# A change to a kernel

A Trainium2 kernel in raw Bass. Each change is traced through the code before it is run; then its result is given, and at the end why.

## The inputs

From the reference program:

~~~python
kernel_name = 'mk_adaln_ffn_d2_seqx_r2_0e5e32'
~~~

The reference program's inputs, by name, type and shape:

~~~text
x: float32 [32, 128, 1024]
itok_B_1_198: int32 [32]
itok_B_0_6: int32 [32]
L0_cond_weights: float32 [200, 128, 128]
L0_ffn_gate_w: float32 [64, 1024]
L0_ffn_wg: float32 [64, 1024, 384]
L0_ffn_wu: float32 [64, 1024, 384]
L0_ffn_wd: float32 [64, 384, 1024]
L1_cond_W: float32 [1024, 1024]
L1_cond_A: float32 [8, 16, 1024]
L1_cond_Bm: float32 [8, 1024, 16]
L1_cond_scalings: float32 [8]
L1_ffn_base_w: float32 [1024, 1024]
L1_ffn_base_b: float32 [1024]
L1_ffn_router_w: float32 [8, 1024]
L1_ffn_router_b: float32 [8]
L1_ffn_lora_A: float32 [8, 1024, 16]
L1_ffn_lora_B: float32 [8, 16, 1024]
~~~

## The kernel

This version passes the check below. Parts that the changes do not touch are left out, as marked.

~~~python
from contextlib import ExitStack
import concourse.bass as bass
from concourse import mybir
F32 = mybir.dt.float32
F32R = mybir.dt.float32r
BF16 = mybir.dt.bfloat16
I32 = mybir.dt.int32
ALU = mybir.AluOpType
ACT = mybir.ActivationFunctionType
AX_X = mybir.AxisListType.X
P = 128
NB = 32
D = 1024
E = 64
I = 384
CAP = 256
TOK = NB * P
NA = 8
R = 16
NX = D + NA + NA * R
CG = [(0, 392), (392, 784), (784, NX)]
MW = NX + 2 * R
XA = [784, NX + R]
ORD = [8, 0, 1, 2, 3, 4, 5, 6, 7]
UN = 1536
# ... lines 26 to 35 left out
        self.eng, self.sem, self.n = eng, sem, 0
# ... lines 37 to 42 left out
def adaln_ffn_kernel(nc, x, cond, adap, w0, gate_w, wg, wu, wd, W, A, Bm, scal,
                     base_w, base_b, router_w, router_b, lora_A, lora_B, out):
# ... lines 45 to 47 left out
    yd = nc.dram_tensor("yd", (TOK + P, D), F32, kind="Internal").ap()
    yd4 = yd.rearrange("t (f s) -> (t f) s", f=4)
    wdr = nc.dram_tensor("wdr", (TOK + P, E), F32, kind="Internal").ap()
    acc = nc.dram_tensor("accd", (TOK + P, D), F32, kind="Internal").ap()
    tab = nc.dram_tensor("tabd", (E * NB + 1, P), F32, kind="Internal").ap()
    tab_v = tab[0:E * NB, :].rearrange("(e i) t -> i e t", i=NB)
    atd = nc.dram_tensor("atd", (NA * P, 2 * P), F32, kind="Internal").ap()
    m8d = nc.dram_tensor("m8d", (3 * P, NX), F32, kind="Internal").ap()
    with ExitStack() as ctx:
        def sb(name, shape, dt, stack=None):
            return (stack or ctx).enter_context(nc.sbuf_tensor(name, shape, dt))
        def sem(name):
            return ctx.enter_context(nc.semaphore(name))
        ps = ctx.enter_context(nc.psum_tensor("ps", [P, 8, 512], F32))
        def bank(b, a=0, z=512, p=P):
            return ps[0:p, b, a:z]
# ... lines 64 to 78 left out
        laR = sb("laR", [P, 8, NA, R], F32)
        bmR = sb("bmR", [P, 8, NA, R], F32)
        moe = ExitStack()
        raw = sb("raw", [P, NRAW, UN], F32, moe)
        rt0 = ExitStack()
        wall = sb("wall", [P, 16, P], F32, rt0)
        yrow = sb("yrow", [P, NY, D], F32, rt0)
        rt0.close()
        hH = sb("hH", [P, 3, CAP], F32R, moe)
        hL = sb("hL", [P, 3, CAP], F32R, moe)
        ot = sb("ot", [P, 2, D], F32, moe)
        Wg = sb("Wg", [P, 2, 2, E], F32, moe)
        tokf = sb("tokf", [P, 4, 2], F32, moe)
        tq = sb("tq", [P, 4, 4, 2], F32, moe)
        idx4 = sb("idx4", [P, 4, 8], I32, moe)
        gu = sb("gu", [P, 2, CAP], F32, moe)
        sil = sb("sil", [P, CAP], F32, moe)
        prod = sb("prod", [P, CAP], F32, moe)
        G = sb("G", [P, 2, 2, P], F32, moe)
        Gj = sb("Gj", [P, 2, P], F32, moe)
        cnt = sb("cnt", [P, 2], F32, moe)
        yts = ExitStack()
        sb("ygap0", [P, 432], F32, yts)
        xkA = sb("xkA", [P, 1, D], F32, yts)
        sb("ygap1", [P, 80], F32, yts)
        yTH = sb("yTH", [P, 2, 8, 2 * P], F32R, yts)
        sb("ygap2", [P, 6 * UN - UN - 4096], F32, yts)
        xkB = sb("xkB", [P, 3, D], F32, yts)
        yTL = sb("yTL", [P, 2, 8, 2 * P], F32R, yts)
# ... lines 108 to 113 stand in the diff
        xt = sb("xt", [P, 4, D], F32, rt)
        gHL = sb("gHL", [P, 8, 2 * E], F32R, rt)
        lgt = sb("lgt", [P, 2, 2 * P], F32, rt)
        eye2 = sb("eye2", [P, E], F32, rt)
        gw = raw[0:E, 0, 0:D]
        gwp = raw[0:E, 1, 0:D]
        zrow = sb("zrow", [P, 256], F32, rt)
        macc = sb("macc", [P, NB + 1, E], BF16, rt)
        mask = sb("mask", [P, 4, E], BF16, rt)
        lgs = sb("lgs", [P, 4, E], F32, rt)
        top8 = sb("m8", [P, 4, 8], F32, rt)
        condi = sb("condi", [P, NB], I32, rt)
        adi = sb("adi", [P, NB], I32, rt)
        cidx = sb("cidx", [P, NB], I32, rt)
        pq = sb("pq", [P, 4], F32, rt)
        se = sb("se", [NB2, 2], F32, rt)
        srow = sb("srow", [NB2, CAP], F32, rt)
        c0s = sb("c0s", [NB2, P + 2], BF16, rt)
        oh1 = sb("oh1", [NB2, CAP], BF16, rt)
        oh = sb("oh", [NB2, CAP], BF16, rt)
        sb("rtgap", [P, 96], F32, rt)
        zz = sb("zz", [P, 4, E], F32, rt)
        zr = sb("zr", [P, 4, E], F32, rt)
        eb = sb("eb", [P, 4, E], F32, rt)
        wm = sb("wm", [P, 4, E], F32, rt)
        sm = sb("sm", [P, 4], F32, rt)
        rc = sb("rc", [P, 4], F32, rt)
        e32 = sb("e32", [P, 2, E], F32, rt)
        tacc = sb("tacc", [P, 2, 2 * E], F32, rt)
        tsum = sb("tsum", [P, 2, E], F32, rt)
        ct = sb("ct", [P, 4, P], F32, rt)
        cb = sb("cb", [P, 4, 2 * E], F32, rt)
        wy = sb("wy", [P, NB, E], F32, rt)
        rt.close()
        Xg = sb("Xg", [P, 2, 4, 256], F32, moe)
        XR = sb("XR", [P, 2, 4, 8, 32], F32, moe)
        XX = sb("XX", [P, 2, 8, 2 * CAP], F32R, moe)
        moe.close()
        x1 = sb("x1", [P, 6, D], F32)
        MH = sb("MH", [P, 8, MW], F32R)
        ML = sb("ML", [P, 8, MW], F32R)
# ... lines 155 to 160 stand in the diff
        BL = sb("BL", [P, 8, NX], F32R, pre)
        pre.close()
        def xin(i):
            n = i // 4
            if i % 4 < NS or n == NB // 4 - 1:
                return xt[:, i % 4, :]
            return (xkB, xkC, xkA)[n // 3][:, n % 3, :]
        ar, lb, arp = x1[:, 4, :], x1[:, 5, :], x1[:, 1, :]
        def xq(t):
            return (bmR if t % 2 else laR)[:, :, :, :].rearrange("p q a r -> p (q a r)")
        def wr(k):
            return x1[:, 2 + k % 2, :].rearrange("p (q d) -> p q d", q=8)
        xT = sb("xT", [P, 8, 8, P], F32R)
        m8 = sb("m8a", [P, 2, NX], F32R)
        lbH = sb("lbH", [P, D], F32R)
        lbL = sb("lbL", [P, D], F32R)
        bias = sb("bias", [P, D], F32)
        rb = sb("rb", [P, NA], F32)
        xas = sb("xas", [P, P], F32)
        xaS = sb("xaS", [P, P], F32R)
        lg2 = sb("lg2", [P, NA], F32)
# ... lines 182 to 186 left out
        e2 = sb("e2", [P, 2, NA], F32)
        g2 = sb("g2", [P, NA], F32)
        sm2 = sb("sm2", [P, 2], F32)
        gate = sb("gate", [P, NA], F32)
# ... lines 191 to 193 left out
        osb = sb("osb", [P, 3, D], F32)
# ... lines 195 to 202 left out
        d_small, d_bc, d_gw, d_la = sem("d_small"), sem("d_bc"), sem("d_gw"), sem("d_la")
# ... lines 204 to 209 left out
        d_wy = sem("d_wy")
        s_c0, s_oh, s_g0, s_rc = sem("s_c0"), sem("s_oh"), sem("s_g0"), sem("s_rc")
        s_lgc = sem("s_lgc")
        d_w = [sem(f"d_w{i}") for i in range(8)]
        WG = [(b, b + 1) for b in range(4)] + [(b, b + 7) for b in range(4, NB, 7)]
        wgroup = {b: g for g, (lo, hi) in enumerate(WG) for b in range(lo, hi)}
        s_pc, s_cst, s_cidx, s_dv, s_zr = sem("s_pc"), sem("s_cst"), sem("s_cidx"), sem("s_dv"), sem("s_zr")
        s_gt, s_gh, s_gl = sem("s_gt"), sem("s_gh"), sem("s_gl")
        s_Y, s_yr, s_yq, s_T, s_yh, s_yl = sem("s_Y"), sem("s_yr"), sem("s_yq"), sem("s_T"), sem("s_yh"), sem("s_yl")
        s_lt, s_lte, s_lg = sem("s_lt"), sem("s_lte"), sem("s_lg")
        s_z, s_e, s_wy, s_mask, s_cum = sem("s_z"), sem("s_e"), sem("s_wy"), sem("s_mask"), sem("s_cum")
        s_cte, s_cb, s_idx = sem("s_cte"), sem("s_cb"), sem("s_idx")
        d_raw = [sem(f"d_raw{i}") for i in range(NRAW)]
        s_H, s_L, s_up, s_dn = sem("s_H"), sem("s_L"), sem("s_up"), sem("s_dn")
        s_tq, s_f, s_c2, s_gs = sem("s_tq"), sem("s_f"), sem("s_c2"), sem("s_gs")
        s_hh, s_hl = sem("s_hh"), sem("s_hl")
        s_x0, s_h0 = sem("s_x0"), sem("s_h0")
        s_sl, s_hp, s_out, s_tok, s_wc = sem("s_sl"), sem("s_hp"), sem("s_out"), sem("s_tok"), sem("s_wc")
        d_g = [sem(f"d_g{i}") for i in range(2)]
        d_xg = [sem(f"d_xg{i}") for i in range(2)]
# ... lines 230 to 236 stand in the diff
        d_ab, d_bi = sem("d_ab"), sem("d_bi")
        d_x1 = [sem(f"d_x1{i}") for i in range(6)]
        d_xq = [sem(f"d_xq{i}") for i in range(2)]
        s_xr, s_arp = sem("s_xr"), sem("s_arp")
        d_o = [sem(f"d_o{i}") for i in range(3)]
        s_at, s_ath, s_atl, s_lbh, s_lbl = sem("s_at"), sem("s_ath"), sem("s_atl"), sem("s_lbh"), sem("s_lbl")
        s_xh, s_xl = sem("s_xh"), sem("s_xl")
        s_xa, s_xat, s_xah, s_xal = sem("s_xa"), sem("s_xat"), sem("s_xah"), sem("s_xal")
        d_at, d_m8, s_xc, s_k8 = sem("d_at"), sem("d_m8"), sem("s_xc"), sem("s_k8")
        d_ga = [sem(f"d_ga{i}") for i in range(2)]
        d_gm = [sem(f"d_gm{i}") for i in range(2)]
        s_mz, s_xz = sem("s_mz"), sem("s_xz")
        s_mm, s_z2, s_e2, s_mg, s_mt, s_mth, s_mtl = [sem(n) for n in ("s_mm", "s_z2", "s_e2", "s_mg", "s_mt", "s_mth", "s_mtl")]
        s_lo, s_fin, s_pb, s_pad = sem("s_lo"), sem("s_fin"), sem("s_pb"), sem("s_pad")
        units, pos = [], {}
        def stream(kinds, e):
            for k in kinds:
                pos[(k, e)] = len(units)
                units.append((k, e))
        for e in range(E):
            stream(["gA", "uA", "gB", "uB", "dA", "dB"] if e else ["gA", "gB", "uA", "uB", "dA", "dB"], e)
        def unit_src(n):
            k, e = units[n]
            h = 0 if k[1] == "A" else 1
            if k[0] == "d":
                return wd[e].rearrange("(j p) h -> p j h", p=P)[:, :, h * 512:(h + 1) * 512]
            v = (wg if k[0] == "g" else wu)[e].rearrange("(p k) i -> p k i", k=8)
            return v[:, 4 * h:4 * h + 4, :]
        def unit_dst(n):
            j = 3 if units[n][0][0] == "d" else 4
            return raw[:, n % NRAW, :].rearrange("p (j c) -> p j c", j=j)
        def wait_retired(eng, n):
            k, e = units[n]
            if k[0] == "d":
# ... lines 271 to 277 stand in the diff
        @block.sync
        def _(eng):
            def load_t(i):
                eng.dma_start(xin(i), x_r[i * P:(i + 1) * P, :]).then_inc(d_x[i % 4], 16)
            eng.dma_start(condi[:, :], bcast(cond, NB)).then_inc(d_small, 16)
            load_t(0)
            eng.dma_start(gw, gate_w).then_inc(d_gw, 16)
            load_t(1)
            eng.dma_start(adi[:, :], bcast(adap, NB)).then_inc(d_bc, 16)
            load_t(2)
            for a in range(NA):
                eng.dma_start(scp[R * a:R * a + R, :],
                              scal[a:a + 1].rearrange("(a n) -> a n", a=1).to_broadcast([R, 1])).then_inc(d_bc, 16)
            def load_unit(n):
                if n >= NRAW:
                    eng.wait_ge(s_L, n - NRAW + 1)
                if n < NRAW:
                    k = units[n][0]
                    v = (wg if k[0] == "g" else wu)[0].rearrange("(f a h j) i -> j h a f i", f=4, a=32, h=2)
                    f0 = 0 if k[1] == "A" else 2
# ... lines 298 to 326 left out
            for n in range(len(units)):
# ... lines 328 to 332 left out
                    eng.wait_ge(d_xg[1], 16)
                load_unit(n)
                if n == 1:
                    for k in range(KEEP):
                        store_kept(k)
                if n == NRAW + 1:
                    for k in range(KEEP, NB // 4):
                        store_kept(k)
                if n >= 100 and n % 4 == 0 and n < 100 + 4 * NA:
                    e = (n - 100) // 4
                    with nc.allow_non_contiguous_dma(reason="64-byte rows"):
                        eng.dma_start(laR[:, :, e, :],
                                      lora_A[e].rearrange("(q p) r -> p q r", p=P)).then_inc(d_la, 16)
                        eng.dma_start(bmR[:, :, e, :],
                                      Bm[e].rearrange("(q p) r -> p q r", p=P)).then_inc(d_la, 16)
            def load_w(k):
                with nc.allow_non_contiguous_dma(reason="128-byte runs"):
                    for f in range(4):
                        c = f * 256 + 32 * k
# ... lines 352 to 373 stand in the diff
                eng.wait_ge(s_ml, 1)
                for h in range(3):
                    eng.dma_start(m8d[h * P:(h + 1) * P, :], (ML if h == 1 else MH)[:, 7, 0:NX].bitcast(F32))\
                       .then_inc(d_m8, 16)
            def store_at():
                eng.wait_ge(s_atl, 2)
                for h, T in enumerate((MH, ML)):
                    eng.dma_start(atd[:, h * P:(h + 1) * P].rearrange("(a p) c -> p a c", p=P),
                                  T[:, 6, 0:D].rearrange("p (a c) -> p a c", a=NA).bitcast(F32)).then_inc(d_at, 16)
            store_m8()
            for k in range(2, 8):
                eng.wait_ge(s_wl, k)
                load_w(k)
                if k == 4:
                    store_at()
            def load_x(t):
                eng.dma_start(x1[:, t % 6, :], acc[t * P:(t + 1) * P, :]).then_inc(d_x1[t % 6], 16)
            eng.wait_ge(d_sc, 32 * E)
            load_x(0)
            load_x(1)
            eng.wait_ge(s_wl, 8)
# ... lines 395 to 404 left out
            eng.wait_ge(s_wl, 9)
            load_x(3)
            eng.wait_ge(s_m, 9)
            eng.dma_start(bias[:, :], bcast(base_b, D)).then_inc(d_bi, 16)
            eng.dma_start(rb[:, :], bcast(router_b, NA)).then_inc(d_bi, 16)
# ... lines 410 to 413 left out
            for t in range(4, NB + 6):
# ... lines 415 to 417 left out
                if t < NB:
                    eng.dma_start(x1[:, t % 6, :], acc[t * P:(t + 1) * P, :]).then_inc(d_x1[t % 6], 16)
# ... lines 420 to 422 left out
            for n, g in enumerate((2, 0, 1)):
                a, z = CG[g][0], min(CG[g][1], D)
# ... lines 425 to 429 left out
        def _(eng):
# ... lines 431 to 434 left out
            eng.affine_select(out=ident[:, :], in_=ident[:, :], compare_op=ALU.not_equal, fill=1.0,
                              base=0, pattern=[[-1, P]], channel_multiplier=1)
            eng.affine_select(out=tri[:, :], in_=tri[:, :], compare_op=ALU.is_ge, fill=0.0,
                              base=0, pattern=[[1, P]], channel_multiplier=-1)
            eng.iota(pf[:, :], [[0, 1]], base=0, channel_multiplier=1, allow_small_or_imprecise_dtypes=True)
            eng.iota(slot[:, :], [[P, 2]], base=0, channel_multiplier=1, allow_small_or_imprecise_dtypes=True)
            eng.iota(dum[:, :], [[0, 1]], base=TOK, channel_multiplier=1, allow_small_or_imprecise_dtypes=True)
            eng.iota(e32[:, :, :], [[0, 2], [NB, E]], base=0, channel_multiplier=0,
# ... lines 443 to 451 left out
            eng.affine_select(out=comp[:, :], in_=comp[:, :], compare_op=ALU.is_ge, fill=0.0,
                              base=-1, pattern=[[-1, P]], channel_multiplier=1)
            eng.iota(srow[:, :], [[1, CAP]], base=0, channel_multiplier=0,
# ... lines 455 to 538 left out
            eng.wait_ge(s_m, 9)
# ... lines 540 to 546 left out
            for t in range(NB):
                eng.wait_ge(d_x1[t % 6], 16 * (t // 6 + 1))
                eng.tensor_tensor(x1[:, t % 6, :], x1[:, t % 6, :], bias[:, :], ALU.add).then_inc(s_pb, 1)
# ... lines 550 to 553 left out
        def _(eng):
# ... lines 555 to 664 left out
            def up(e):
                eng.wait_ge(s_vl, 2 * e + 2)
                for b in range(3):
                    n = 3 * e + b
                    if n >= 2:
                        eng.wait_ge(s_gs, n - 1)
# ... lines 671 to 676 left out
                            s, o = (u + 2) % NHL, (k % 4) * I + b * P
                            wh, wl, xx = HR[:, s, o:o + P], LR[:, s, o:o + P], XX[:, e % 2, k, :]
                            if k == 0:
                                eng.matmul(bank(out), wh, xx, start=True, stop=False)
                                eng.matmul(bank(out, 0, CAP), wl, xx[:, 0:CAP], start=False, stop=False)
                            else:
                                eng.matmul(bank(out, 0, CAP), wl, xx[:, 0:CAP], start=False, stop=False)
                                mm = eng.matmul(bank(out), wh, xx, start=False, stop=(k == 7))
                    mm.then_inc(s_up, 1)
            def down(e):
                eng.wait_ge(s_L, pos[("dB", e)] + 1)
                for j in range(3):
                    eng.wait_ge(s_hl, 3 * e + j + 1)
                    for o in range(4):
                        c, h = divmod(o, 2)
                        if j == 0 and e:
                            eng.wait_ge(s_out, 4 * (e - 1) + o + 1)
                        s = (pos[("dA" if h == 0 else "dB", e)] + 2) % NHL
                        for m, (X, Wt) in enumerate([(hH, HR), (hL, HR), (hH, LR)]):
                            mm = eng.matmul(bank(4 + o), X[:, j, c * P:(c + 1) * P], Wt[:, s, j * 512:(j + 1) * 512],
# ... lines 697 to 720 stand in the diff
            for e in range(E):
                up(e)
                down(e)
            turn_b(16)
            eng.wait_ge(s_bl, 18)
            for j in range(9):
                eng.wait_ge(s_wl, j + 1)
                if j >= 2:
                    eng.wait_ge(s_ml, j - 1)
                if j == 1:
                    eng.wait_ge(s_out, 4 * E)
                if j == 3:
                    eng.wait_ge(s_arp, 1)
                    for f in range(2):
                        for r in range(4):
                            q = 4 * f + r
                            mm = eng.transpose(bank(6 + f, r * P, (r + 1) * P), arp[:, q * P:(q + 1) * P], ident[:, :])
                        mm.then_inc(s_at, 1)
                b0 = 3 * (j % 2)
                for q in range(8):
                    for m, (X, Y) in enumerate([(WH, BH), (WH, BL), (WL, BH)]):
# ... lines 742 to 744 left out
                mm.then_inc(s_m, 1)
# ... lines 746 to 763 left out
            def lora(t, groups=(0, 1, 2)):
# ... lines 765 to 768 left out
                for m, (X, Y) in enumerate([(mgH, lbH), (mgH, lbL), (mgL, lbH)]):
                    for g in groups:
                        a, z = CG[g]
                        z = min(z, D)
# ... lines 773 to 832 left out
        def _(eng):
            def evac_y(i):
# ... lines 835 to 838 left out
                eng.activation(yrow[:, i % NY, 0:512].rearrange("q (f j a) -> q f a j", f=2, j=8),
                               bank(0).rearrange("q (f a j) -> q f a j", f=2, j=8), ACT.Copy).then_inc(s_yr, 1)
# ... lines 841 to 844 left out
            def high_y(i, f):
# ... lines 846 to 849 left out
                eng.activation(yTH[:, p % 2, 4 * f:4 * f + 4, c * P:(c + 1) * P],
                               bank(2 + f).rearrange("p (k t) -> p k t", k=4), ACT.Copy).then_inc(s_yh, 1)
            def evac_l(p):
# ... lines 853 to 855 left out
                eng.activation(lgt[:, p % 2, :], bank(4, 0, 2 * P), ACT.Copy).then_inc(s_lte, 1)
            def copy_l(p):
# ... lines 858 to 862 left out
                eng.activation(lgs[:, b:b + 2, :], bank(5, 0, 2 * E).rearrange("p (c e) -> p c e", c=2), ACT.Copy)\
# ... lines 864 to 867 left out
            def copy_c(q):
# ... lines 869 to 872 left out
                eng.activation(ct[:, q % 4, :], bank(6 + q % 2, 0, P), ACT.Copy)
                eng.activation(cb[:, q % 4, :], bank(6 + q % 2, P, 2 * P), ACT.Copy).then_inc(s_cte, 1)
# ... lines 875 to 878 left out
            def share(i):
                eng.wait_ge(s_rc, i + 1)
                eng.activation(wy[:, i, :], wm[:, i % 4, :], ACT.Copy, scale=rc[:, i % 4:i % 4 + 1]).then_inc(s_wy, 1)
# ... lines 882 to 887 left out
            eng.activation(gHL[:, :, 0:E], bank(4).rearrange("p (k e) -> p k e", k=8), ACT.Copy).then_inc(s_gh, 1)
# ... lines 889 to 911 left out
            def split(k, e):
# ... lines 913 to 920 left out
                eng.activation(HR[:, (n + 2) % NHL, :], raw[:, n % NRAW, :], ACT.Copy).then_inc(s_H, 1)
            def spread(e):
# ... lines 923 to 925 left out
                for q in range(4):
                    eng.activation(tq[0:32, e % 4, q, :], tokf[32 * q:32 * q + 32, e % 4, :], ACT.Copy)\
                       .then_inc(s_tq, 1)
                eng.wait_ge(s_tq, 4 * e)
                for f in range(1, 4):
                    eng.activation(tq[32 * f:32 * f + 32, e % 4, :, :], tq[0:32, e % 4, :, :], ACT.Copy)\
                       .then_inc(s_f, 1)
            def high_0(n):
                eng.wait_ge(s_x0, n + 1)
                c, g = divmod(n, 2)
                eng.activation(XX[:, 0, 4 * g:4 * g + 4, c * P:(c + 1) * P],
                               bank(4 + n).rearrange("p (j t) -> p j t", j=4), ACT.Copy).then_inc(s_h0, 1)
            def high_x(e, c):
# ... lines 939 to 943 left out
                if e >= 2:
                    eng.wait_ge(s_up, 3 * (e - 1))
                eng.activation(XX[:, e % 2, :, c * P:(c + 1) * P].rearrange("p j (q t) -> p q j t", q=4), XR[:, c, :, :, :],
                               ACT.Copy).then_inc(s_vh, 1)
            def copy_2(n):
                eng.wait_ge(s_up, n + 1)
                if n:
                    eng.wait_ge(s_hp, n)
                b0 = 2 * (n % 2)
                eng.activation(gu[:, :, :], ps[:, b0:b0 + 2, CAP:2 * CAP], ACT.Copy).then_inc(s_c2, 1)
            def silu(n):
                eng.wait_ge(s_gs, n + 1)
                eng.activation(sil[:, :], gu[:, 0, :], ACT.Silu).then_inc(s_sl, 1)
            def high_h(n):
                e, b = divmod(n, 3)
                eng.wait_ge(s_hp, n + 1)
                if e:
                    eng.wait_ge(s_dn, 4 * e)
                eng.activation(hH[:, b, :], prod[:, :], ACT.Copy).then_inc(s_hh, 1)
            def result(e, c, h):
                if e:
                    eng.wait_ge(d_sc, 32 * e)
                eng.wait_ge(s_wc, e + 1)
# ... lines 967 to 972 stand in the diff
                    eng.activation(BH[:, :, D:D + NA], bank(0, 0, 64).rearrange("p (q a) -> p q a", q=8), ACT.Copy)\
                       .then_inc(s_bh, 1)
                else:
                    j, f = divmod(n - 1, 2)
                    eng.activation(BH[:, 4 * f:4 * f + 4, j * P:(j + 1) * P],
                                   bank(n % 4).rearrange("p (q n) -> p q n", q=4), ACT.Copy).then_inc(s_bh, 1)
            split("gA", 0)
            split("gB", 0)
            spread(1)
            split("uA", 0)
            split("uB", 0)
            eng.activation(sil[:, 0:1], pf[:, 0:1], ACT.Silu)
            for n in range(4):
                high_0(n)
            split("dA", 0)
            split("dB", 0)
            copy_2(0)
            silu(0)
            high_h(0)
# ... lines 992 to 1003 left out
            high_h(2)
            for k in ("uA", "gB", "uB", "dA"):
                split(k, 1)
            for e in range(1, E):
                if e < E - 2:
                    spread(e + 2)
                for o in range(4):
                    result(e - 1, o // 2, o % 2)
                if e < E - 1:
                    high_x(e + 1, 0)
                    high_x(e + 1, 1)
                split("dB", e)
                copy_2(3 * e)
                silu(3 * e)
                high_h(3 * e)
                if e + 1 < E:
                    split("gA", e + 1)
                copy_2(3 * e + 1)
                silu(3 * e + 1)
# ... lines 1023 to 1055 stand in the diff
                b0 = 3 * (j % 2)
                if k == 8:
                    eng.activation(MH[:, 7, 0:784].rearrange("p (g n) -> p g n", g=2), ps[:, b0:b0 + 2, 0:392], ACT.Copy,
                                   scale=scp[:, 0:1])
                    eng.activation(MH[:, 7, 784:NX], bank(b0 + 2, 0, NX - 784), ACT.Copy, scale=scp[:, 0:1])\
                       .then_inc(s_mh, 1)
                    return
                if k == 6:
                    eng.wait_ge(d_at, 32)
                if k == 7:
                    eng.wait_ge(d_m8, 48)
                eng.activation(MH[:, k, 0:784].rearrange("p (g n) -> p g n", g=2), ps[:, b0:b0 + 2, 0:392], ACT.Copy)
                eng.activation(MH[:, k, 784 + R:NX + R], bank(b0 + 2, 0, NX - 784), ACT.Copy).then_inc(s_mh, 1)
            def high_t():
                for f in range(2):
                    eng.wait_ge(s_at, f + 1)
                    eng.activation(MH[:, 6, 0:D].rearrange("p (a k r) -> p k a r", a=NA, k=8)[:, 4 * f:4 * f + 4],
                                   bank(6 + f).rearrange("p (k a r) -> p k a r", k=4, a=NA), ACT.Copy).then_inc(s_ath, 1)
            def high_r(t):
                eng.wait_ge(s_xr, t + 1)
                if t >= 4:
                    eng.wait_ge(s_mm, t - 3)
                eng.activation(xth(t).rearrange("p j (q t) -> p q j t", q=4), xr(t), ACT.Copy).then_inc(s_xh, 1)
            def copy_a(t):
                eng.wait_ge(d_ga[t % 2], 16 * (t // 2 + 1))
                if t >= 2:
                    eng.wait_ge(s_mm, t - 1)
                c = XA[t % 2]
                for h, T in enumerate((MH, ML)):
                    mm = eng.activation(T[:, :, c:c + R],
                                        ats[:, t % 2, h * P:(h + 1) * P].rearrange("p (k r) -> p k r", k=8), ACT.Copy)
                mm.then_inc(s_xc, 1)
            def high_a(t):
                eng.wait_ge(s_xat, t + 1)
                if t:
                    eng.wait_ge(s_k8, t)
                eng.activation(xaS[:, :], bank(6, 0, P), ACT.Copy).then_inc(s_xah, 1)
            def exp2(t):
                eng.wait_ge(s_z2, t + 1)
                if t >= 2:
                    eng.wait_ge(s_mg, t - 1)
                eng.activation(e2[:, t % 2, :], z2[:, 0:NA], ACT.Exp).then_inc(s_e2, 1)
            def high_g(t):
                eng.wait_ge(s_mt, t + 1)
# ... lines 1100 to 1106 stand in the diff
                if j == 8:
                    copy_a(0)
                    high_r(0)
                high_m(j)
                if j + 2 < 9:
                    high_w(j + 2)
                if j == 2:
                    high_t()
            copy_a(1)
            eng.wait_ge(d_ab, 32)
            high_r(1)
            eng.activation(lbH[:, :], lb, ACT.Copy).then_inc(s_lbh, 1)
            for t in range(NB):
                if t:
                    high_a(t - 1)
                if t and t + 1 < NB:
                    copy_a(t + 1)
                if t:
                    exp2(t - 1)
                if t + 2 < NB:
# ... lines 1127 to 1133 left out
        def _(eng):
# ... lines 1135 to 1152 left out
            eng.tensor_tensor(gHL[:, :, E:2 * E], bank(4).rearrange("p (k e) -> p k e", k=8),
                              gHL[:, :, 0:E].bitcast(F32), ALU.subtract).then_inc(s_gl, 1)
# ... lines 1155 to 1165 left out
            def evac_q(i):
# ... lines 1167 to 1170 left out
                eng.tensor_copy(yrow[:, i % NY, 512:D].rearrange("q (f j a) -> q f a j", f=2, j=8),
                                bank(1).rearrange("q (f a j) -> q f a j", f=2, j=8)).then_inc(s_yq, 1)
            def low_y(i, f):
# ... lines 1174 to 1176 left out
                eng.tensor_tensor(yTL[a], bank(2 + f).rearrange("p (k t) -> p k t", k=4), yTH[a].bitcast(F32),
                                  ALU.subtract).then_inc(s_yl, 1)
# ... lines 1179 to 1182 left out
            def shift(i):
                eng.wait_ge(s_dv, seen["m", i])
                b = i % 4
                eng.tensor_scalar(zz[:, b, :], lgs[:, b, :], top8[:, b, 0:1], ZMIN, ALU.subtract, ALU.max)\
# ... lines 1187 to 1304 left out
            def split(k, e):
# ... lines 1306 to 1309 left out
                eng.tensor_tensor(LR[:, (n + 2) % NHL, :], raw[:, n % NRAW, :], HR[:, (n + 2) % NHL, :].bitcast(F32),
                                  ALU.subtract).then_inc(s_L, 1)
            def low_0(n):
# ... lines 1313 to 1315 left out
                mm = eng.tensor_tensor(XX[:, 0, 4 * g:4 * g + 4, lo:lo + P],
                                       bank(4 + n).rearrange("p (j t) -> p j t", j=4),
                                       XX[:, 0, 4 * g:4 * g + 4, hi:hi + P].bitcast(F32), ALU.subtract)
# ... lines 1319 to 1327 left out
            def low_x(e, c):
                eng.wait_ge(s_vh, 2 * (e - 1) + c + 1)
                lo, hi = CAP + c * P, c * P
                eng.tensor_tensor(XX[:, e % 2, :, lo:lo + P].rearrange("p j (q t) -> p q j t", q=4), XR[:, c, :, :, :],
                                  XX[:, e % 2, :, hi:hi + P].rearrange("p j (q t) -> p q j t", q=4).bitcast(F32),
                                  ALU.subtract).then_inc(s_vl, 1)
# ... lines 1334 to 1337 left out
            def join(n):
                b0 = 2 * (n % 2)
                eng.wait_ge(s_c2, n + 1)
                eng.tensor_tensor(gu[:, :, :], ps[:, b0:b0 + 2, 0:CAP], gu[:, :, :], ALU.add).then_inc(s_gs, 1)
# ... lines 1342 to 1346 left out
            def low_h(n):
                eng.wait_ge(s_hh, n + 1)
                eng.tensor_tensor(hL[:, n % 3, :], prod[:, :], hH[:, n % 3, :].bitcast(F32), ALU.subtract)\
# ... lines 1350 to 1387 left out
            low_h(0)
            split("dB", 0)
            join(1)
            turn_x(1, 0)
            product(1)
            turn_x(1, 1)
            low_h(1)
            count(2)
            token(2)
            join(2)
            low_x(1, 0)
            product(2)
            low_x(1, 1)
            low_h(2)
            column(0)
            column(1)
            index(2)
            for k in ("gA", "uA", "gB", "uB"):
                split(k, 1)
# ... lines 1407 to 1412 stand in the diff
                    turn_x(e + 1, 1)
                    if e + 2 < E:
                        index(e + 2)
                    low_x(e + 1, 0)
                    low_x(e + 1, 1)
                join(3 * e)
                if e < E - 1:
                    column(e + 1)
                product(3 * e)
                low_h(3 * e)
                split("dB", e)
                join(3 * e + 1)
                if e < E - 3:
                    count(e + 3)
                product(3 * e + 1)
                if e < E - 3:
                    token(e + 3)
# ... lines 1430 to 1445 stand in the diff
                    ins = eng.tensor_tensor(BL[:, :, D:D + NA], bank(0, 0, 64).rearrange("p (q a) -> p q a", q=8),
                                            BH[:, :, D:D + NA].bitcast(F32), ALU.subtract)
                else:
                    j, f = divmod(n - 1, 2)
                    a = (slice(None), slice(4 * f, 4 * f + 4), slice(j * P, (j + 1) * P))
# ... lines 1451 to 1462 stand in the diff
            def low_m(j):
                k = ORD[j]
                eng.wait_ge(s_mh, j + 1)
                b0 = 3 * (j % 2)
                if k == 8:
                    for g, (a, z) in enumerate(CG):
                        mm = eng.scalar_tensor_tensor(ML[:, 7, a:z], bank(b0 + g, 0, z - a), scp[:, 0:1],
                                                      MH[:, 7, a:z].bitcast(F32), ALU.mult, ALU.subtract)
                    mm.then_inc(s_ml, 1)
                    return
                eng.tensor_tensor(ML[:, k, 0:784].rearrange("p (g n) -> p g n", g=2), ps[:, b0:b0 + 2, 0:392],
                                  MH[:, k, 0:784].rearrange("p (g n) -> p g n", g=2).bitcast(F32), ALU.subtract)
                eng.tensor_tensor(ML[:, k, 784 + R:NX + R], bank(b0 + 2, 0, NX - 784),
                                  MH[:, k, 784 + R:NX + R].bitcast(F32), ALU.subtract).then_inc(s_ml, 1)
            def permute_a():
                eng.wait_ge(d_ab, 32)
                for f in range(4):
                    mm = eng.tensor_copy(arp.rearrange("p (j f i) -> p f j i", f=4, j=8)[:, f],
                                         ar.rearrange("p (f j i) -> p f j i", f=4, j=8)[:, f])
                mm.then_inc(s_arp, 1)
            def low_t():
                for f in range(2):
                    eng.wait_ge(s_ath, f + 1)
                    a = (slice(None), slice(4 * f, 4 * f + 4))
                    eng.tensor_tensor(ML[:, 6, 0:D].rearrange("p (a k r) -> p k a r", a=NA, k=8)[a],
                                      bank(6 + f).rearrange("p (k a r) -> p k a r", k=4, a=NA),
                                      MH[:, 6, 0:D].rearrange("p (a k r) -> p k a r", a=NA, k=8)[a].bitcast(F32),
                                      ALU.subtract).then_inc(s_atl, 1)
            def low_r(t):
                eng.wait_ge(s_xh, t + 1)
                if t >= 4:
                    eng.wait_ge(s_mm, t - 3)
                eng.tensor_tensor(xtl(t).rearrange("p j (q t) -> p q j t", q=4), xr(t),
# ... lines 1496 to 1502 stand in the diff
                    permute_a()
                if j == 8:
                    turn_r(0)
                    low_r(0)
                low_m(j)
                if j + 2 < 9:
                    low_w(j + 2)
                if j == 2:
                    low_t()
            eng.memset(z2[:, 8:14], 1e30).then_inc(s_pad, 1)
            def copy_3(t):
                eng.wait_ge(s_mm, t + 1)
                if t == 0:
                    eng.wait_ge(s_xz, 1)
                else:
                    eng.wait_ge(s_xat, t)
                b2, o = lbank(t) + 2, 0 if t % 2 == 0 else 392 - R
                eng.tensor_copy(xas[:, 0:3 * R].rearrange("p (h r) -> p h r", h=3),
                                bank(b2, o, o + R).unsqueeze(1).to_broadcast([P, 3, R])).then_inc(s_xa, 1)
            def low_a(t):
                eng.wait_ge(s_xah, t + 1)
                eng.tensor_tensor(xaS[2 * R:3 * R, :], ps[2 * R:3 * R, 6, 0:P], xaS[2 * R:3 * R, :].bitcast(F32),
                                  ALU.subtract).then_inc(s_xal, 1)
            def gate_of(t):
                b2, o = lbank(t) + 2, D - XA[0] + R * (1 - t % 2)
# ... lines 1528 to 1531 left out
                ch.link(eng.tensor_tensor(lg2[:, :], bank(b2, o, o + NA), rb[:, :], ALU.add))
# ... lines 1533 to 1535 left out
                ch.link(eng.tensor_scalar(z2[:, 0:NA], lg2[:, :], mx2[:, 0:1], ZMIN, ALU.subtract, ALU.max))
# ... lines 1537 to 1540 left out
                ch.link(eng.scalar_tensor_tensor(g2[:, :], zr2[:, 0:NA], 0.5, e2[:, t % 2, :], ALU.is_ge, ALU.mult,
# ... lines 1542 to 1546 left out
                eng.tensor_tensor(mg[:, :].rearrange("p (a r) -> p a r", a=NA),
                                  bank(b2, o + NA, o + NA + P).rearrange("p (a r) -> p a r", a=NA),
                                  gate[:, :].unsqueeze(2).to_broadcast([P, NA, R]), ALU.mult).then_inc(s_mg, 1)
            def low_g(t):
                eng.wait_ge(s_mth, t + 1)
                eng.tensor_tensor(mgL[:, :], bank(7, 0, P), mgH[:, :].bitcast(F32), ALU.subtract)\
                   .then_inc(s_mtl, 1)
            def final(t):
# ... lines 1555 to 1559 left out
                eng.tensor_tensor(osb[:, t % 3, 0:784].rearrange("p (g n) -> p g n", g=2), ps[:, b0:b0 + 2, 0:392],
                                  x1[:, s, 0:784].rearrange("p (g n) -> p g n", g=2), ALU.add).then_inc(s_fin, 1)
                eng.tensor_tensor(osb[:, t % 3, 784:D], bank(b0 + 2, o, o + D - 784), x1[:, s, 784:D],
                                  ALU.add).then_inc(s_fin, 1)
            def final_last():
# ... lines 1565 to 1568 left out
                for n, g in enumerate((2, 0, 1)):
                    a, z = CG[g]
                    z = min(z, D)
                    i = o if g == 2 else 0
                    eng.wait_ge(s_lo, t + 1 + n)
                    eng.tensor_tensor(osb[:, t % 3, a:z], bank(b0 + g, i, i + z - a), x1[:, s, a:z], ALU.add)\
# ... lines 1575 to 1578 left out
            eng.tensor_tensor(lbL[:, :], lb, lbH[:, :].bitcast(F32), ALU.subtract).then_inc(s_lbl, 1)
# ... lines 1580 to 1620 left out
~~~

## The check

Each version is built for the chip and then run in the instruction-level simulator with its race detector on. The run must end, and the outputs must be finite and agree with the reference within bounds. A version can fail by a data race, a semaphore race, a deadlock, NaN or inf, wrong values, a read of memory that it has not written, or a refusal by the build. The simulator fills memory that was never written with NaN and refuses most reads of bytes that still belong to an earlier tile.

## Change 1, to the kernel above

~~~diff
--- before.py
+++ after.py
@@ -108,6 +108,10 @@
         sb("ygap3", [P, 6 * UN - 4096], F32, yts)
         xkC = sb("xkC", [P, 3, D], F32, yts)
         yts.close()
+        xbs = ExitStack()
+        sb("xbgap", [P, 2 * UN], F32, xbs)
+        xbA = sb("xbA", [P, 3, D], F32, xbs)
+        xbs.close()
         HR = sb("HR", [P, NHL, UN], F32R, moe)
         LR = sb("LR", [P, NHL, UN], F32R, moe)
         rt = ExitStack()
@@ -155,6 +159,7 @@
         ats = sb("ats", [P, 2, 2 * P], F32)
         xr0 = sb("xr0", [P, 4, 8, 32], F32)
         pre = ExitStack()
+        sb("wgap", [P, 464], F32, pre)
         WL = sb("WL", [P, 2, 8, P], F32R, pre)
         WH = sb("WH", [P, 2, 8, P], F32R, pre)
         BH = sb("BH", [P, 8, NX], F32R, pre)
@@ -230,7 +235,7 @@
         d_wg = [sem(f"d_wg{i}") for i in range(2)]
         s_vt, s_vh, s_vl, s_i4, s_gwp = sem("s_vt"), sem("s_vh"), sem("s_vl"), sem("s_i4"), sem("s_gwp")
         d_sc = sem("d_sc")
-        d_bw = [sem(f"d_bw{i}") for i in range(5)]
+        d_bw = [sem(f"d_bw{i}") for i in range(4)]
         d_wr = [sem(f"d_wr{i}") for i in range(2)]
         s_bf, s_bh, s_bl, s_wh, s_wl = sem("s_bf"), sem("s_bh"), sem("s_bl"), sem("s_wh"), sem("s_wl")
         s_m, s_mh, s_ml = sem("s_m"), sem("s_mh"), sem("s_ml")
@@ -271,7 +276,11 @@
                 eng.wait_ge(s_dn, 4 * (e + 1))
             else:
                 eng.wait_ge(s_up, 3 * (e + 1))
-        SB = [0, 1, 4, 5]
+        XB = [0, 1, 4, 5, 3]
+        def base(j):
+            return xbA[:, j, :] if j < 3 else x1[:, XB[j - 3], :]
+        def base_group(j):
+            return 0 if j < 3 else 1 if j < 5 else 2
         def bcast(ap1, n):
             return ap1.rearrange("(a n) -> a n", a=1).to_broadcast([P, n])
         block = ctx.enter_context(nc.Block())
@@ -352,22 +361,21 @@
                         eng.dma_start(wr(k)[:, :, 32 * f:32 * f + 32],
                                       W.rearrange("(q p) d -> p q d", p=P)[:, :, c:c + 32]).then_inc(d_wr[k % 2], 16)
             def load_b(j):
-                if j >= 4:
-                    eng.wait_ge(s_bf, 2 * j - 5)
-                eng.dma_start(x1[:, SB[j % 4], :], base_w[j * P:(j + 1) * P, :]).then_inc(d_bw[j % 4], 16)
+                eng.dma_start(base(j), base_w[j * P:(j + 1) * P, :]).then_inc(d_bw[base_group(j)], 16)
+            eng.wait_ge(s_dn, 4 * (E - 1))
+            for j in range(3):
+                load_b(j)
             eng.wait_ge(s_L, len(units) - 2)
-            eng.dma_start(x1[0:NA, 2, :], router_w).then_inc(d_bw[4], 16)
-            load_b(0)
-            load_b(1)
+            eng.dma_start(x1[0:NA, 2, :], router_w).then_inc(d_bw[3], 16)
+            load_b(3)
+            load_b(4)
             eng.wait_ge(s_L, len(units))
-            load_b(2)
-            load_b(3)
-            load_w(1)
+            for j in range(5, 8):
+                load_b(j)
             eng.wait_ge(s_bf, 1)
             load_w(0)
-            for j in range(4, 8):
-                load_b(j)
             eng.wait_ge(s_bf, 17)
+            load_w(1)
             eng.dma_start(ar, A.rearrange("a r d -> (a r) d")).then_inc(d_ab, 16)
             eng.dma_start(lb, lora_B.rearrange("e r d -> (e r) d")).then_inc(d_ab, 16)
             def store_m8():
@@ -697,24 +705,26 @@
                                             start=(j == 0 and m == 0), stop=(j == 2 and m == 2))
                         if j == 2:
                             mm.then_inc(s_dn, 1)
-                        if e == E - 1 and j >= 1:
-                            turn_b(8 * (j - 1) + 2 * o)
-                            turn_b(8 * (j - 1) + 2 * o + 1)
+                        if e == E - 1:
+                            for n in ([o], [4 + 2 * o, 5 + 2 * o], [12 + o])[j]:
+                                turn_b(n)
             def turn_b(n):
+                if n == 2:
+                    eng.wait_ge(s_gs, 3 * E)
                 if n == 0:
-                    eng.wait_ge(d_bw[4], 16)
-                    eng.wait_ge(s_gs, 3 * E)
+                    eng.wait_ge(d_bw[3], 16)
+                    eng.wait_ge(s_gs, 3 * E - 1)
                     for q in range(8):
                         mm = eng.transpose(bank(0, q * NA, (q + 1) * NA), x1[0:NA, 2, q * P:(q + 1) * P],
                                            ident[0:NA, 0:NA])
                 else:
                     j, f = divmod(n - 1, 2)
-                    eng.wait_ge(d_bw[j % 4], 16 * (j // 4 + 1))
+                    eng.wait_ge(d_bw[base_group(j)], 16 * (3, 2, 3)[base_group(j)])
                     if n >= 4:
                         eng.wait_ge(s_bl, n - 2)
                     for r in range(4):
                         q = 4 * f + r
-                        mm = eng.transpose(bank(n % 4, r * P, (r + 1) * P), x1[:, SB[j % 4], q * P:(q + 1) * P],
+                        mm = eng.transpose(bank(n % 4, r * P, (r + 1) * P), base(j)[:, q * P:(q + 1) * P],
                                            ident[:, :])
                 mm.then_inc(s_bf, 1)
             turn_0()
@@ -967,6 +977,16 @@
                 eng.wait_ge(s_dn, 4 * e + 2 * c + h + 1)
                 eng.activation(ot[:, c, h * 512:(h + 1) * 512], bank(4 + 2 * c + h), ACT.Copy,
                                scale=wcol[:, c * E + e:c * E + e + 1]).then_inc(s_out, 1)
+            def high_w(j):
+                k = ORD[j]
+                if k < 8:
+                    eng.wait_ge(d_wr[k % 2], 64 * (k // 2 + 1))
+                    src = wr(k)
+                else:
+                    src = bmR[:, :, :, :].rearrange("p q a r -> p q (a r)")
+                if j >= 2:
+                    eng.wait_ge(s_m, j - 1)
+                eng.activation(WH[:, j % 2, :, :], src, ACT.Copy).then_inc(s_wh, 1)
             def high_b(n):
                 eng.wait_ge(s_bf, n + 1)
                 if n == 0:
@@ -1023,33 +1043,26 @@
                 high_h(3 * e + 1)
                 if e + 1 < E:
                     split("uA", e + 1)
+                else:
+                    eng.wait_ge(s_dn, 4 * (E - 1))
+                    eng.wait_ge(d_la, 16 * 16)
+                    high_w(0)
                 copy_2(3 * e + 2)
+                if e == E - 1:
+                    eng.activation(BH[:, :, D + NA:NX], laR[:, :, :, :].rearrange("p q a r -> p q (a r)"), ACT.Copy)\
+                       .then_inc(s_bh, 1)
                 silu(3 * e + 2)
                 high_h(3 * e + 2)
                 if e + 1 < E:
                     for k in ("gB", "uB", "dA"):
                         split(k, e + 1)
-            eng.wait_ge(d_la, 16 * 16)
-            eng.activation(BH[:, :, D + NA:NX], laR[:, :, :, :].rearrange("p q a r -> p q (a r)"), ACT.Copy)\
-               .then_inc(s_bh, 1)
-            for n in range(8):
+            for n in range(12):
                 high_b(n)
             for o in range(4):
                 result(E - 1, o // 2, o % 2)
-                high_b(8 + 2 * o)
-                high_b(9 + 2 * o)
+                high_b(12 + o)
             high_b(16)
             eng.wait_ge(s_dn, 4 * E)
-            def high_w(j):
-                k = ORD[j]
-                if k < 8:
-                    eng.wait_ge(d_wr[k % 2], 64 * (k // 2 + 1))
-                    src = wr(k)
-                else:
-                    src = bmR[:, :, :, :].rearrange("p q a r -> p q (a r)")
-                if j >= 2:
-                    eng.wait_ge(s_m, j - 1)
-                eng.activation(WH[:, j % 2, :, :], src, ACT.Copy).then_inc(s_wh, 1)
             def high_m(j):
                 k = ORD[j]
                 eng.wait_ge(s_m, j + 1)
@@ -1100,7 +1113,6 @@
                 if t:
                     eng.wait_ge(s_lo, t)
                 eng.activation(mgH[:, :], bank(7, 0, P), ACT.Copy).then_inc(s_mth, 1)
-            high_w(0)
             high_w(1)
             eng.wait_ge(d_sc, 32 * E)
             for j in range(9):
@@ -1407,6 +1419,12 @@
             count(3)
             token(3)
             split("dA", 1)
+            def low_w(j):
+                k = ORD[j]
+                eng.wait_ge(s_wh, j + 1)
+                src = wr(k) if k < 8 else bmR[:, :, :, :].rearrange("p q a r -> p q (a r)")
+                eng.tensor_tensor(WL[:, j % 2, :, :], src, WH[:, j % 2, :, :].bitcast(F32), ALU.subtract)\
+                   .then_inc(s_wl, 1)
             for e in range(1, E):
                 if e < E - 1:
                     turn_x(e + 1, 0)
@@ -1430,16 +1448,19 @@
                 low_h(3 * e + 1)
                 if e + 1 < E:
                     split("gA", e + 1)
+                else:
+                    low_w(0)
                 join(3 * e + 2)
+                if e == E - 1:
+                    eng.wait_ge(s_up, 3 * E)
+                    eng.wait_ge(s_bh, 1)
+                    eng.tensor_tensor(BL[:, :, D + NA:NX], laR[:, :, :, :].rearrange("p q a r -> p q (a r)"),
+                                      BH[:, :, D + NA:NX].bitcast(F32), ALU.subtract).then_inc(s_bl, 1)
                 product(3 * e + 2)
                 low_h(3 * e + 2)
                 if e + 1 < E:
                     for k in ("uA", "gB", "uB", "dA"):
                         split(k, e + 1)
-            eng.wait_ge(s_up, 3 * E)
-            eng.wait_ge(s_bh, 1)
-            eng.tensor_tensor(BL[:, :, D + NA:NX], laR[:, :, :, :].rearrange("p q a r -> p q (a r)"),
-                              BH[:, :, D + NA:NX].bitcast(F32), ALU.subtract).then_inc(s_bl, 1)
             for n in range(17):
                 eng.wait_ge(s_bh, n + 2)
                 if n == 0:
@@ -1451,12 +1472,6 @@
                     ins = eng.tensor_tensor(BL[a], bank(n % 4).rearrange("p (q n) -> p q n", q=4),
                                             BH[a].bitcast(F32), ALU.subtract)
                 ins.then_inc(s_bl, 1)
-            def low_w(j):
-                k = ORD[j]
-                eng.wait_ge(s_wh, j + 1)
-                src = wr(k) if k < 8 else bmR[:, :, :, :].rearrange("p q a r -> p q (a r)")
-                eng.tensor_tensor(WL[:, j % 2, :, :], src, WH[:, j % 2, :, :].bitcast(F32), ALU.subtract)\
-                   .then_inc(s_wl, 1)
             def turn_r(t):
                 eng.wait_ge(d_xq[t % 2], 64 * (t // 2 + 1))
                 eng.transpose(xr(t).rearrange("p q j t -> p (q j t)"), xq(t)).then_inc(s_xr, 1)
@@ -1496,7 +1511,6 @@
                                   xth(t).rearrange("p j (q t) -> p q j t", q=4).bitcast(F32),
                                   ALU.subtract).then_inc(s_xl, 1)
             eng.wait_ge(s_dn, 4 * E)
-            low_w(0)
             low_w(1)
             for j in range(9):
                 if j == 1:
~~~

### Trace

1. Hunks in order.
- xbs: a new overlay `xbgap` (2*UN words) plus `xbA` (3*D), closed before `HR`.
- `wgap` of 464 words goes in front of WL, WH, BH, BL.
- d_bw has four semaphores instead of five.
- SB is replaced by `base(j)` and `base_group(j)`.
- SP reorders the base_w, router and W loads.
- PE moves turn_b into all three j passes of `down(E-1)` and loosens its first s_gs wait.
- ACT moves high_w(0) and the laR copy to BH into iteration e=63; high_b is split 12+4+1.
- DVE moves low_w(0) and the laR part of BL into e=63.

2. What are NRAW and NHL, whose lines are left out? For `n < NRAW` the load picks only `wg` or `wu`, and stream(0) begins gA, gB, uA, uB, dA, so NRAW is at most 4. The old code filled x1[0..2] after s_L>=382 and x1[4..5] after 384, which fits 4. The yts overlay spans exactly 16*UN, with xkB ending and yTL starting at 8*UN, so NHL=8.

3. Addresses in words from raw's start. raw ends at 6144. hH through cnt add 5706, and with cnt padded to 32 bytes 5712, so HR starts at 11856. HR slot s is 11856+1536s. LR starts at 24144: slots 0 and 1 reach 27216, slot 2 ends at 28752, slot 3 at 30288, and slots 4 to 7 end at 36432. Xg ends at 38480, XR at 40528, XX at 48720. Second layout: x1 6144, MH to 15680, ML to 25216, ats and xr0 to 26752, wgap to 27216. WL takes 27216-29264, WH 29264-31312, BH 31312-40592, BL 40592-49872.

4. Who owns the slots? Unit n uses (n+2)%8. For e=63 the units 378..383 use 4,5,6,7,0,1. For e=62, dA=376 and dB=377 use slots 2 and 3. xbA starts at 11856+3072 and covers HR slots 2 and 3 exactly. Its loads follow `eng.wait_ge(s_dn, 4 * (E - 1))`, so down(62) has read them. The earlier ACT write and DVE read of those slots precede down(62) through its s_L wait. This overlay is clear.

5. Is WL[0]/WH[0] early too early? high_w(0) writes 29264-30288, inside LR slot 3 and ending at the first word of slot 4, which up(63) still reads. It waits s_dn>=252, so slot 3 is retired. WL[0] is 27216-28240, starting exactly where LR slot 2 begins; slot 1 (dB of e=63, still unread) ends there. low_w(0) waits s_wh>=1, which follows s_dn 252. The margin is zero words on both sides and depends on the 32-byte padding of cnt. Without padding HR would start at 11850 and slot 4 at 30282, touching WH[0] by six words. The 464 gap lands exactly on the padded boundary, so the padded layout is the consistent reading.

6. Sources for these: bmR and laR have 16 DMAs into d_la, and ACT waits 256, the full total. DVE inherits that through s_wh and s_bh. All operands are fp32 SBUF copies and subtracts into F32R outputs, the same forms as before.

7. laR part of BH: columns 1032-1160 of rows q, from 32344 to 40592. They cross LR slots 5-7, Xg, XR and the first words of XX slot 0. The copy stands after copy_2(191), which waits s_up>=192, so all of up(63) is finished and XR's readers ended before it. BL's part waits s_up 3*E and s_bh>=1. It lies in XX rows and above; wy there is long dead. The e=63 down pass reads only slots 0 and 1, below 27216.

8. x1 targets. Router to x1[2] (2048-3072, raw slot 1), base 3 and 4 to x1[0], x1[1] (raw slots 0 and 1): units 380 and 381 are finished at s_L>=382. base 5, 6, 7 go to x1[4], x1[5], x1[3], raw slots 2 and 3, after s_L>=384. load_w(0) overwrites x1[2] after s_bf>=1, the router transpose. load_w(1) overwrites x1[3], where base 7 sits, only after s_bf>=17. ar and lb in x1[4], x1[5] come after the same wait.

9. Do shared semaphores mislead? The Trainium skill's DMA page warns that two DMAs in flight on one semaphore let a partial count pass. Group 0 has three loads and turn_b waits 48; group 1 two and 32; group 2 three and 48. Each wait is the whole total, so no partial count serves. d_bw[3] has one load and waits 16.

10. PSUM banks. n=190 uses banks 0,1; n=191 banks 2,3. turn_b(0) and (1) use banks 0,1 after s_gs>=191, meaning join(190), itself behind copy_2(190). turn_b(2) waits s_gs>=192 before bank 2, and turn_b(3) follows in PE order. For n>=4, s_bl>=n-2: the laR part gives 1 and low_b(n-4) gives n-2. n=4 waits 2, n=11 waits 9, n=16 waits 14. Accumulation in banks 4-7 shares no bank, so no zero region meets the transposes.

11. Could the interleaving deadlock? PE j=0 reaches turn_b(2), needing join(191). That needs copy_2(191), behind high_w(0), whose s_dn 252 comes from down(62). DVE low_w(0) needs only s_wh 1. Closed.
Middle: turn_b(4) needs low_b(0), after low_h(191). high_h(191) needs product(191), not the j=1 pass. high_b(0..11) need turns 0..11, which use s_bl up to 9, low_b(7).
Last: result(63,0) needs the j=2, o=0 matmul, issued before turn_b(12). turn_b(15) needs s_bl 13, low_b(11), whose high_b(11) precedes every result. turn_b(16) needs low_b(12), behind high_b(12) after result 0, which needs turn_b(12), already issued. No cycle. The s_out waits in down(63) concern result(62), at the head of ACT's iteration 63.

12. SP's added s_dn wait follows all unit loads, so it starves none. The removed `s_bf, 2*j-5` waits guarded reused slots; eight distinct buffers now exist, so nothing needs them.

13. Counts. s_bh: laR first, then 17 high_b, and DVE waits n+2. s_bl reaches 18, matching PE's wait. s_wh and s_wl still count once per j. high_w, low_w and base are defined before use. xbA overlaps MH and ML; high_m writes follow s_m, after all turns.

14. Space: BL's end rises by 1856 bytes to 49872 words. With laR and bmR that is 51920 words, 207680 bytes, against about 212992 usable, leaving 5312 for the persistent tiles in lines 64-78. Those are left out, so the sum cannot be completed.

15. Weighing: no printed line gives a race, cycle or wrong count. The riskiest access is WL[0]/WH[0] in LR slots 2 and 3 beside live slots 1 and 4. It is closed by `eng.wait_ge(s_dn, 4 * (E - 1))` before high_w(0) and by the 464-word gap. Residual doubt lies in padding and unseen space. The forecast is a pass.

Verdict before the run: it passes the check (chance of passing: 86 in 100).

### Result

The version failed with a data race.

~~~text
RaceCondition: Single-core race (core 0)
WRITE(xT) without proper synchronization with prior op READ(WH) which is PE instruction #9861, but this WRITE is only synchronized with PE instructions through #9822.
Prior Instruction I-16293 :  PE Matmult out=[dt.float32@ps_set+1024:[[4096, 128], [1, 376]]] in=[dt.float32r@BH_set+5424:[[9280, 128], [1, 376]], dt.float32r@WH_set+512:[[2048, 128], [1, 128]]] start_tensor_calc=False stop_tensor_calc=False tile_size=(128, 128) tile_position=(0, 0) 
Current Instruction I-29915 : DVE TensorTensor wait:S[s_xh]>=1 out=[dt.float32r@xT_set+3072:[[8192, 128], [32, 4], [128, 8], [1, 32]]] in=[dt.float32@xr0_set:[[1024, 128], [1, 1024]], dt.float32@xT_set+1024:[[8192, 128], [32, 4], [128, 8], [1, 32]]] op=AluOpType.subtract  update:S[s_xl]++1
~~~

## Trying a fix

The DVE write is `low_r(0)`: words 3072 to 4095 of `xT`. PE #9861 reads `WH` from word 512, slot 0, q=4, and each pass has 72 matmuls, so it is the 39th of j=8; the DVE knows only j=7, through #9822. Formerly `WL` began where `xT` begins, so the low half lay on `WH` slot 1 and the high half, from word 1024, on `WL` slot 1, both free during j=8. The change's `wgap` belongs to `pre`, so it moves `WL` and `WH` by 464 words but not `xT`. `WH` slot 0 now spans 2512 to 3535 and q=4 spans 3024 to 3151, meeting 3072. The high half likewise meets `WL` slot 0, 464 to 1487. `xT` must move with them; putting the gap on `ctx` mends both overlaps without delaying any instruction.

~~~diff
--- before.py
+++ after.py
@@ -160,5 +160,5 @@
         xr0 = sb("xr0", [P, 4, 8, 32], F32)
         pre = ExitStack()
-        sb("wgap", [P, 464], F32, pre)
+        sb("wgap", [P, 464], F32)
         WL = sb("WL", [P, 2, 8, P], F32R, pre)
         WH = sb("WH", [P, 2, 8, P], F32R, pre)
~~~

`WL`, `WH`, `BH` and `BL` keep the changed addresses, and `xT` begins with `WL` again, so both early halves fall in the slot 1 buffers. Every later tile returns to its old place relative to `BH` and `BL`. Those tiles end 464 words higher, likely well below the end of `BL`, so the space maximum should not grow. No wait or count changes. The risk is a hidden fault after j=8 or a left-out early write. Chance of passing: 91 in 100.

The patched version passed the check.

The run confirms that moving `wgap` out of `pre` ends the reported race, and the check found no second fault behind it; the patched version was not run on a chip. The patch cures the fault, keeps the whole change and adds no wait. What it gives up is 464 words that stay reserved after `pre.close()`. That each pass has 72 matmuls, groups innermost, rests on left-out lines, though #9822 and #9861 fit it. The `WL` overlap was mended but never reported separately.

## Why change 1 failed

The deciding rule is that a tile placed over closed ones may be written only where their readers have finished. For t=0 neither `high_r` nor `low_r` waits on s_mm, and `low_m(7)` vouches only for s_m of 8. In the earlier kernel the exact alignment put both writes on the slot 1 buffers, whose last matmul readers, those of j=7, are covered by that same s_m of 8; no wait covered the slot 0 readers of j=8. A chip can be harmed: the Trainium skill's architecture overview calls unsynchronised access to the same memory a real hazard, since a matmul and a Vector instruction are ordered only by a semaphore.

The trace in hindsight. No step visited `xT`. Step 3 laid out "ats and xr0 to 26752, wgap to 27216" and stopped at BL, never placing the tiles declared after `pre.close()`. Step 15 then named the 464-word gap, with the s_dn wait, as what closes the WL/WH risk. They close it against LR only, on the older side; the newer side was assumed safe. Its sentence that no printed line gives a race was therefore false.

The printed code showed it: `xT = sb("xT", [P, 8, 8, P], F32R)` follows `pre.close()`, and `high_r(0)` and `low_r(0)` run at `j == 8` with a wait on s_mm only for `t >= 4`. With base 26752 unchanged, every one of the eight rows meets WL[0], WH[0] or BH, all still read at j=8, so the row mapping was not needed.

Step 13's counts hold, and the recounted addresses in steps 3 to 7 stand. The patched version keeps them, since it changes only where the tiles after `pre.close()` begin.

To carry over. When a gap is added inside a closed overlay, place the tiles allocated after its close as well, and check that every early write into them still lands only on slots whose readers its waits cover.
